# A change to a kernel

A Trainium2 kernel in raw Bass. Each change is traced through the code before it is run; then its result is given, and at the end why.

## The inputs

The reference program's inputs, by name, type and shape:

~~~text
L0_attn_hidden_states: float32 [8, 512, 128]
L0_attn_Wq: float32 [128, 128]
L0_attn_bq: float32 [128]
L0_attn_Wk: float32 [128, 128]
L0_attn_bk: float32 [128]
L0_attn_Wv: float32 [128, 128]
L0_attn_bv: float32 [128]
L0_attn_Wo: float32 [384, 128]
L0_attn_bo: float32 [128]
L0_attn_Wg: float32 [128, 3]
L0_attn_bg: float32 [3]
L0_attn_Wc: float32 [512, 128]
L0_attn_bc: float32 [128]
L0_attn_Ws: float32 [128, 1]
L0_attn_bs: float32 [1]
L0_ffn_Wq: float32 [1024, 128]
L0_ffn_keys: float32 [8, 32, 2, 64]
L0_ffn_W_down: float32 [8192, 128]
L0_ffn_W_up: float32 [8192, 128]
~~~

## The kernel

This version passes the check below. Parts that the changes do not touch are left out, as marked.

~~~python
from contextlib import ExitStack
import concourse.bass as bass
from concourse import mybir
from concourse.alu_op_type import AluOpType as ALU
F32 = mybir.dt.float32
ACT = mybir.ActivationFunctionType
AX_X = mybir.AxisListType.X
P = 128
RATIO = 4
SELECT_K = 64
WINDOW = 32
STEP_W = WINDOW // 2
N_HEADS = 16
COMP, SEL, WIN = range(3)
HEADS = 8
KEYS = 32
DKEY = 64
TOPK = 16
VECS = 2 * HEADS
ROW_LEN = [TOPK // (i + 1) for i in range(TOPK)]
CANDS = sum(ROW_LEN)
RUNS = []
# ... lines 23 to 33 left out
def program(nc, x, wq, bq, wk, bk, wv, bv, wo, bo, wg, bg, wc, bc, ws, bs,
            ffn_wq, ffn_keys, ffn_down, ffn_up, out):
    B, L, D = x.shape
    assert D == P and L % P == 0 and B % 2 == 0
    TB = L // P
    TILES = B * TB
# ... lines 40 to 44 left out
    SCALE = float((D // N_HEADS) ** -0.5)
    HK = HEADS * KEYS
    assert TB == 4 and BLOCKS == P and TB * WKEYS + CS <= 512 and 2 * HK <= 512
    ctx = ExitStack()
    with ctx:
        def sb(name, shape, dt=F32):
            return ctx.enter_context(nc.sbuf_tensor(name, shape, dt))
        def bank(name):
            return ctx.enter_context(nc.psum_tensor(name, [P, 512], F32))
        def sem(name):
            return ctx.enter_context(nc.semaphore(name))
        sim_bank = [bank(f"sim{i}") for i in range(2)]
        scratch = [bank(f"scratch{i}") for i in range(2)]
        s_bank = bank("s_bank")
# ... lines 59 to 64 stand in the diff
        neg_half = sb("neg_half", [P, TB])
        win_mask = sb("win_mask", [P, WKEYS])
        wq_sb, wk_sb, wv_sb = (sb(n, [P, D]) for n in ("wq_sb", "wk_sb", "wv_sb"))
        wc_sb = sb("wc_sb", [P, RATIO, D])
        wo_sb = sb("wo_sb", [P, 3, D])
        wz_sb = sb("wz_sb", [P, 4])
        bq_sb, bqs_sb, bk_sb, bv_sb, bc_sb = (sb(n, [P, 1]) for n in ("bq_sb", "bqs_sb", "bk_sb", "bv_sb", "bc_sb"))
        bz_sb = sb("bz_sb", [4, 1])
        bo_row = sb("bo_row", [1, D])
        fwq_sb = sb("fwq_sb", [P, HEADS, D])
        keys_sb = sb("keys_sb", [P, 2, P])
        keysT = sb("keysT", [P, HK])
        sim_w = sb("sim_w", [P, VECS * KEYS])
        down_sb = sb("down_sb", [CANDS, D])
        downT = sb("downT", [P, CANDS])
        up_sb = sb("up_sb", [CANDS, D])
# ... lines 81 to 95 stand in the diff
        gates = sb("gates", [P, TILES, 3])
        sc8 = sb("sc8", [B, L])
        sel_a = sb("sel_a", [B, L])
        sel_b = sb("sel_b", [B, L])
# ... lines 100 to 124 left out
        mv2 = sb("mv2", [P, TB, 2])
        var2 = sb("var2", [P, TB])
        rstd2 = sb("rstd2", [P, TB])
        prod2 = sb("prod2", [P, TB])
        nmr2 = sb("nmr2", [P, TB])
# ... lines 130 to 145 left out
        actT = sb("actT", [CANDS, L])
        tanh_f = sb("tanh_f", [P, TB, D])
        half_f = sb("half_f", [P, TB, D])
        y1 = sb("y1", [P, TB, D])
# ... lines 150 to 163 stand in the diff
        sim_ready, sim_top8, sim_used, top_done = sem("sim_ready"), sem("sim_top8"), sem("sim_used"), sem("top_done")
        shift_done, cand_ready = sem("shift_done"), sem("cand_ready")
        best8, best8_out, best_done, left_done = sem("best8"), sem("best8_out"), sem("best_done"), sem("left_done")
        exp_best, exp_done, den_done, rden_done = sem("exp_best"), sem("exp_done"), sem("den_done"), sem("rden_done")
        prob_done, wgt_done, c_ready, c_out = sem("prob_done"), sem("wgt_done"), sem("c_ready"), sem("c_out")
        act_done, f_ready, f_out = sem("act_done"), sem("f_ready"), sem("f_out")
        sel_step, rank_out, rankT_ready, rankT_out, pick_done = (
            sem(n) for n in ("sel_step", "rank_out", "rankT_ready", "rankT_out", "pick_done"))
        gate_exp, gate_step = sem("gate_exp"), sem("gate_step")
        s_ready, s_masked, max_done, p_exp, rinv_done, rgate_done, p_scaled = (
            sem(n) for n in ("s_ready", "s_masked", "max_done", "p_exp", "rinv_done", "rgate_done", "p_scaled"))
# ... lines 175 to 189 stand in the diff
        passed = {e: sem(f"passed_{i}") for i, e in enumerate(nc.engines)}
        def wait_reg(eng, signal, value):
# ... lines 192 to 224 stand in the diff
            sp.wait_ge(rank_out, 1)
            sp.dma_start(rank32[:, :], sel_rank[:, :].rearrange("b (t l) -> b t l", t=TB)).then_inc(y_stored, 16)
            load_tiles(1)
            with sp.Fori(2, B) as b:
                load_tiles(b)
                store_y(b - 2)
            store_y(B - 2)
            store_y(B - 1)
# ... lines 233 to 247 stand in the diff
                ins.then_inc(consts, 1)
                pool.wait_ge(consts, steps[0])
            step(nc.gpsimd.memset(ident[:, :], 0.0))
            step(nc.gpsimd.affine_select(out=ident[:, :], in_=ident[:, :], compare_op=ALU.not_equal, fill=1.0,
# ... lines 252 to 257 left out
            step(nc.gpsimd.memset(win_mask[:, :], TAKEN))
            for w in range(WPT):
# ... lines 260 to 276 stand in the diff
                if not (first and n < 1):
                    pool.wait_ge(cand_ready, n)
                nc.gpsimd.tensor_tensor(shifted[:, :, :], top[d][:, :, :],
                                        top[d][:, :, 0:1].to_broadcast([P, VECS, TOPK]),
                                        ALU.subtract).then_inc(shift_done, 1)
# ... lines 282 to 291 left out
            def weigh(n, j, first=False):
# ... lines 293 to 296 left out
                nc.gpsimd.tensor_tensor(prob[:, :, :], e_all[d][:, :, :], e_left[d][:, :, :],
                                        ALU.subtract).then_inc(prob_done, 1)
# ... lines 299 to 302 left out
                nc.gpsimd.tensor_tensor(wgt[d][:, :, :], prob[:, :, :],
                                        rden[d][:, :].unsqueeze(2).to_broadcast([P, HEADS, CANDS]),
                                        ALU.mult).then_inc(wgt_done, 1)
            def gelu_times_weights(b):
                pool.wait_ge(c_out, b + 1)
                nc.gpsimd.tensor_tensor(actT[:, :], geluT[:, bass.ts(b, L)], c_sb[:, :],
                                        ALU.mult).then_inc(act_done, 1)
            def scale_probs(b):
                pool.wait_ge(rinv_done, b + 1)
                nc.gpsimd.tensor_tensor(rgate[:, 0:TB], rinv[:, 0:TB], gates[:, bass.ts(b, TB), WIN], ALU.mult)
                nc.gpsimd.tensor_tensor(rgate[:, TB:TB + 2], rinv[:, TB:TB + 2],
                                        gates[:, bass.ds(b * TB, 1), COMP:SEL + 1].rearrange("p a g -> p (a g)"),
                                        ALU.mult).then_inc(rgate_done, 1)
                pool.wait_ge(rgate_done, b + 1)
                nc.gpsimd.tensor_tensor(p_win[:, :, :], p_win[:, :, :],
                                        rgate[:, 0:TB].unsqueeze(2).to_broadcast([P, TB, WKEYS]), ALU.mult)
                nc.gpsimd.tensor_tensor(p_cs[:, 0:BLOCKS], p_cs[:, 0:BLOCKS],
                                        rgate[:, TB:TB + 1].to_broadcast([P, BLOCKS]), ALU.mult)
                nc.gpsimd.tensor_tensor(p_cs[0:SELECT_K, BLOCKS:CS], p_cs[0:SELECT_K, BLOCKS:CS],
                                        rgate[0:SELECT_K, TB + 1:TB + 2].to_broadcast([SELECT_K, SELECT_K]),
# ... lines 323 to 335 stand in the diff
                pool.wait_ge(y_step, 3 * b + 1)
                nc.gpsimd.tensor_tensor(y2[:, :, :], y1[:, :, :], half_f[:, :, :], ALU.add).then_inc(y_step, 1)
                pool.wait_ge(y_step, 3 * b + 2)
                pool.wait_ge(s_done, b + 1)
                nc.gpsimd.tensor_tensor(y3[:, :, :], y2[:, :, :], s_norm[:, :, :], ALU.mult).then_inc(y_step, 1)
                pool.wait_ge(y_step, 3 * b + 3)
                pool.wait_ge(y_stored, 16 * (b + 1))
                nc.gpsimd.tensor_tensor(y_sb[:, :, :], y3[:, :, :], x_sb[:, bass.ts(b, TB), :],
                                        ALU.add).then_inc(y_done, 1)
# ... lines 345 to 351 stand in the diff
                    if j == 2 and not first:
                        gelu_times_weights(b - 1)
                    build_cands(n, j, first)
                    if j == 0 and not first:
# ... lines 356 to 361 stand in the diff
            weigh(TILES - 2, 0)
            norm2(B - 1)
            weigh(TILES - 1, 1)
            gelu_times_weights(B - 1)
# ... lines 366 to 405 stand in the diff
                if not (first and n < 2):
                    act.wait_ge(rden_done, n - 1)
                nc.scalar.activation(e_best[d][:, :, :], best[d][:, :, :], ACT.Exp).then_inc(exp_best, 1)
                if not (first and n < 2):
                    act.wait_ge(wgt_done, n - 1)
                nc.scalar.activation(e_all[d][:, :, :], cand[d][:, :, :], ACT.Exp)
                act.wait_ge(left_done, 2 * n + 2)
                nc.scalar.activation(e_left[d][:, :, :], left[d][:, :, :], ACT.Exp).then_inc(exp_done, 1)
            def unit(b, k, outs):
                act.wait_ge(unit_full, m_unit(b, k) + 1)
                for dst, cols, bias, scale in outs:
                    src = scratch[k % 2][0:dst.shape[0], cols:cols + dst.shape[1]]
# ... lines 418 to 421 left out
                last.then_inc(unit_out, 1)
            def norm_attention(b):
                act.wait_ge(norm2_ready, b + 1)
                for j in range(TB):
                    last = nc.scalar.activation(s_norm[:, j, :], out_bank[:, bass.ts(j, D)], ACT.Identity,
                                                bias=nmr2[:, j:j + 1], scale=rstd2[:, j:j + 1])
                last.then_inc(s_done, 1)
            def weights_out(b):
                act.wait_ge(c_ready, TB * b + TB)
                nc.scalar.activation(c_sb[:, :], c_bank[0:CANDS, :], ACT.Copy).then_inc(c_out, 1)
            def silu_parts(b):
                act.wait_ge(f_ready, b + 1)
                f_v = f_bank[:, :].rearrange("p (t d) -> p t d", t=TB)
                nc.scalar.activation(tanh_f[:, :, :], f_v, ACT.Tanh, scale=0.5)
                nc.scalar.activation(half_f[:, :, :], f_v, ACT.Copy, scale=0.5).then_inc(f_out, 1)
# ... lines 437 to 443 stand in the diff
                        overlap = bass.AP(scratch[U_QW % 2], 0, [[512, P], [STEP_W, L // WINDOW], [1, WINDOW]])
                        nc.scalar.activation(qw[:, :].rearrange("p (w t) -> p w t", t=WINDOW), overlap, ACT.Identity,
                                             bias=bqs_sb[:, 0:1], scale=SCALE).then_inc(unit_out, 1)
                        unit(b, U_KW, [(kw[:, :], 0, bk_sb, 1.0)])
                        unit(b, U_VW, [(vw[:, :], 0, bv_sb, 1.0)])
                        unit(b, U_COMP, [(csT[:, 0:BLOCKS], 0, bc_sb, 1.0)])
                    if j == 1:
# ... lines 451 to 454 left out
                        unit(b, U_QK, [(qcs[:, :], 0, bqs_sb, SCALE), (kcs[:, :], CS, bk_sb, 1.0)])
                        unit(b, U_V, [(vcs[:, :], 0, bv_sb, 1.0)])
                    if j == 2:
                        if not first:
# ... lines 459 to 464 stand in the diff
                                                 bias=nmax[:, g:g + 1], accum_out=rsum[:, g:g + 1])
                        nc.scalar.activation(p_cs[:, 0:BLOCKS], s_bank[:, TB * WKEYS:TB * WKEYS + BLOCKS], ACT.Exp,
                                             bias=nmax[:, TB:TB + 1], accum_out=rsum[:, TB:TB + 1])
                        nc.scalar.activation(p_cs[0:SELECT_K, BLOCKS:CS],
                                             s_bank[0:SELECT_K, TB * WKEYS + BLOCKS:TB * WKEYS + CS], ACT.Exp,
                                             bias=nmax[0:SELECT_K, TB + 1:TB + 2],
# ... lines 471 to 480 left out
            exps(TILES - 2, 0)
            norm_attention(B - 1)
            exps(TILES - 1, 1)
            weights_out(B - 1)
# ... lines 485 to 493 stand in the diff
                last.then_inc(counter, 1)
                wait_reg(dve, counter, before + 1)
                for j in range(TB):
                    last = nc.vector.bn_aggr(mv[:, j, :], st[:, j, :])
                last.then_inc(done, 1)
# ... lines 499 to 530 stand in the diff
                    dve.wait_ge(rden_done, n)
                dve.wait_ge(exp_best, n + 1)
                nc.vector.tensor_reduce(den[:, :], e_best[d][:, :, :], AX_X, ALU.add).then_inc(den_done, 1)
# ... lines 534 to 562 left out
            def take_best(n, j, first=False):
                d = j % 2
                halves = [range(h * HALF_H, (h + 1) * HALF_H) for h in range(2)]
                if not (first and n < 2):
                    dve.wait_ge(exp_best, n - 1)
                wait_reg(dve, cand_ready, n + 1)
                for hs in halves:
                    for h in hs:
                        last = nc.vector.max(best[d][:, h, 0:8], cand[d][:, h, :])
                    last.then_inc(best8, 1)
                if not (first and n < 1):
                    dve.wait_ge(left_done, 2 * n)
                for k, hs in enumerate(halves):
                    wait_reg(dve, best8, 2 * n + 1 + k)
                    for h in hs:
                        last = nc.vector.match_replace(out=crest[:, h, :], in_to_replace=best[d][:, h, 0:8],
                                                       in_values=cand[d][:, h, :], imm_value=TAKEN)
                    last.then_inc(best8_out, 1)
                for k, hs in enumerate(halves):
                    wait_reg(dve, best8_out, 2 * n + 1 + k)
                    for h in hs:
                        last = nc.vector.max(best[d][:, h, 8:16], crest[:, h, :])
                    last.then_inc(best_done, 1)
                if not (first and n < 2):
                    dve.wait_ge(exp_done, n - 1)
                for k, hs in enumerate(halves):
                    wait_reg(dve, best_done, 2 * n + 1 + k)
                    for h in hs:
                        last = nc.vector.match_replace(out=left[d][:, h, :], in_to_replace=best[d][:, h, 8:16],
                                                       in_values=crest[:, h, :], imm_value=TAKEN)
                    last.then_inc(left_done, 1)
# ... lines 594 to 596 left out
            def select_tokens():
                dve.wait_ge(sc8_in, 16)
                k = 0
                src, dst = sc8, sel_a
                for r in range(SELECT_K // 8):
                    k += 1
                    chain(k, nc.vector.max(sel_m[:, :], src[:, :]))
                    k += 1
                    chain(k, nc.vector.match_replace(out=dst[:, :], in_to_replace=sel_m[:, :],
                                                     in_values=src[:, :], imm_value=NO_SCORE))
                    src, dst = dst, (sel_b if dst is sel_a else sel_a)
                k += 1
                chain(k, nc.vector.tensor_scalar(sel_mask[:, :], src[:, :], NO_SCORE, None, ALU.is_equal))
                k += 1
                chain(k, nc.vector.tensor_tensor_scan(sel_cnt[:, :], sel_mask[:, :], zero_row[0:B, :], 0.0,
                                                      ALU.add, ALU.add))
                nc.vector.tensor_tensor(sel_rank[:, :], sel_cnt[:, :], sel_mask[:, :], ALU.mult).then_inc(rank_out, 1)
            def normalise_gates():
                dve.wait_ge(gate_exp, 1)
# ... lines 616 to 632 left out
            def maxima(b):
                dve.wait_ge(s_ready, b + 1)
                nc.vector.tensor_tensor(s_win[:, :, :], s_bank[:, 0:TB * WKEYS].rearrange("p (g k) -> p g k", g=TB),
                                        win_mask[:, :].unsqueeze(1).to_broadcast([P, TB, WKEYS]),
                                        ALU.add).then_inc(s_masked, 1)
                nc.vector.tensor_reduce(nmax[:, TB:TB + 1], s_bank[:, TB * WKEYS:TB * WKEYS + BLOCKS], AX_X, ALU.max,
                                        negate=True)
                nc.vector.tensor_reduce(nmax[0:SELECT_K, TB + 1:TB + 2],
                                        s_bank[0:SELECT_K, TB * WKEYS + BLOCKS:TB * WKEYS + CS], AX_X, ALU.max,
                                        negate=True)
                dve.wait_ge(s_masked, b + 1)
                nc.vector.tensor_reduce(nmax[:, 0:TB], s_win[:, :, :], AX_X, ALU.max, negate=True).then_inc(max_done, 1)
            def norm2_stats(b):
                dve.wait_ge(out_ready, b + 1)
                stats_of(lambda j: out_bank[:, bass.ts(j, D)], st2, mv2, stats2, b, mean2)
            def body(b, first=False):
                for j in range(TB):
# ... lines 650 to 673 stand in the diff
            with dve.Fori(1, B) as b:
                body(b)
            denominators(TILES - 2, 0, False)
            norm2_stats(B - 1)
            take_best(TILES - 1, 1)
            denominators(TILES - 1, 1, False)
        @block.tensor
# ... lines 681 to 719 stand in the diff
                    pe.wait_ge(sim_used, 2 * n - 2)
                mm(sim_bank[j % 2][:, :], xTc[:, j, :], sim_w[:, :], start=True, stop=True).then_inc(sim_ready, 1)
# ... lines 722 to 733 left out
            def project_windows(b):
                for k, w in ((U_QW, wq_sb), (U_KW, wk_sb), (U_VW, wv_sb)):
                    o = fill(m_unit(b, k), k % 2)
                    mm(o[:, 0:WTOK], w[:, :], xT_all[:, bass.ds(b * L, WTOK)],
                       start=True, stop=True).then_inc(unit_full, 1)
                o = fill(m_unit(b, U_COMP), U_COMP % 2)
                rows = xT_all[:, bass.ts(b, L)].rearrange("p (c r) -> p r c", r=RATIO)
                for r in range(RATIO):
                    last = mm(o[:, 0:BLOCKS], wc_sb[:, r, :], rows[:, r, :], start=(r == 0), stop=(r == RATIO - 1))
                last.then_inc(unit_full, 1)
            def project_selected(b):
# ... lines 745 to 750 left out
                last.then_inc(unit_full, 1)
                o = fill(m_unit(b, U_SELT), U_SELT % 2, m_unit(b, U_SEL))
                nc.tensor.transpose(o[:, 0:SELECT_K], xsel[:, :], ident[0:SELECT_K, 0:SELECT_K]).then_inc(unit_full, 1)
                o = fill(m_unit(b, U_QK), U_QK % 2, m_unit(b, U_SELT))
                mm(o[:, 0:CS], wq_sb[:, :], csT[:, :], start=True, stop=True)
                mm(o[:, CS:2 * CS], wk_sb[:, :], csT[:, :], start=True, stop=True).then_inc(unit_full, 1)
                o = fill(m_unit(b, U_V), U_V % 2)
# ... lines 758 to 764 stand in the diff
                    mm(s_bank[:, bass.ts(g, WKEYS)], qw[:, bass.ts(g, P)], kw[:, k0:k0 + WKEYS], start=True, stop=True)
                c0 = TB * WKEYS
                mm(s_bank[:, c0:c0 + BLOCKS], qcs[:, 0:BLOCKS], kcs[:, 0:BLOCKS], start=True, stop=True)
                mm(s_bank[0:SELECT_K, c0 + BLOCKS:c0 + CS], qcs[:, BLOCKS:CS], kcs[:, BLOCKS:CS],
                   start=True, stop=True).then_inc(s_ready, 1)
            def values_out(b):
# ... lines 771 to 774 left out
                last.then_inc(unit_full, 1)
                o = fill(m_unit(b, U_VWC), U_VWC % 2)
                mm(o[:, 0:D], vcs[:, 0:BLOCKS], wo_sb[:, COMP, :], start=True, stop=True)
                mm(o[0:SELECT_K, D:2 * D], vcs[:, BLOCKS:CS], wo_sb[:, SEL, :], start=True, stop=True).then_inc(unit_full, 1)
            def attention_out(b, first=False):
# ... lines 780 to 783 left out
                last.then_inc(unit_full, 1)
                o = fill(m_unit(b, U_PTC), U_PTC % 2)
                nc.tensor.transpose(o[:, 0:P], p_cs[:, 0:BLOCKS], ident[:, :])
                nc.tensor.transpose(o[0:SELECT_K, P:P + SELECT_K], p_cs[0:SELECT_K, BLOCKS:CS],
                                    ident[0:SELECT_K, 0:SELECT_K]).then_inc(unit_full, 1)
                pe.wait_ge(unit_out, m_unit(b, U_PTC) + 1)
                if not first:
                    pe.wait_ge(s_done, b)
                for j in range(TB):
# ... lines 793 to 795 left out
                    mm(o, ones_row[:, :], bo_row[:, :], start=False, stop=False)
                    if j == 0:
                        mm(o, pT_cs[:, 0, :], vwc[:, 0, :], start=False, stop=False)
# ... lines 799 to 808 stand in the diff
                        if first:
                            pe.wait_ge(y_stored, 16)
                            nc.tensor.transpose(f_bank[:, 0:TILES], rank32[:, :],
                                                ident[0:TILES, 0:TILES]).then_inc(rankT_ready, 1)
                        project_selected(b)
                        attention_scores(b, first)
                    if j == 2:
                        values_out(b)
                        if not first:
                            experts_out(b - 1)
# ... lines 819 to 838 stand in the diff
_INS = ["L0_attn_hidden_states", "L0_attn_Wq", "L0_attn_bq", "L0_attn_Wk", "L0_attn_bk", "L0_attn_Wv",
        "L0_attn_bv", "L0_attn_Wo", "L0_attn_bo", "L0_attn_Wg", "L0_attn_bg", "L0_attn_Wc", "L0_attn_bc",
# ... lines 841 to 856 left out
~~~

## The check

Each version is built for the chip and then run in the instruction-level simulator with its race detector on. The run must end, and the outputs must be finite and agree with the reference within bounds. A version can fail by a data race, a semaphore race, a deadlock, NaN or inf, wrong values, a read of memory that it has not written, or a refusal by the build. The simulator fills memory that was never written with NaN and refuses most reads of bytes that still belong to an earlier tile.

## Change 1, to the kernel above

~~~diff
--- before.py
+++ after.py
@@ -59,6 +59,7 @@
         out_bank = bank("out_bank")
         c_bank = bank("c_bank")
         f_bank = bank("f_bank")
+        h_bank = [c_bank, out_bank]
         ident = sb("ident", [P, P])
         ones_row = sb("ones_row", [1, P])
         rank_row = sb("rank_row", [P, SELECT_K])
@@ -81,15 +82,15 @@
         x_sb = sb("x_sb", [P, TILES, D])
         xn_all = sb("xn_all", [P, TILES, D])
         xT_all = sb("xT_all", [P, TILES * P])
-        xns = [sb(f"xns{i}", [P, TB, D]) for i in range(2)]
         xTc = sb("xTc", [P, TB, P])
-        st1 = sb("st1", [P, TB, 6])
+        st1 = [sb(f"st1_{i}", [P, TB, 6]) for i in range(2)]
         mv1 = [sb(f"mv1_{i}", [P, TB, 2]) for i in range(2)]
+        var1 = [sb(f"var1_{i}", [P, TB]) for i in range(2)]
         rstd1 = [sb(f"rstd1_{i}", [P, TB]) for i in range(2)]
+        prod1 = [sb(f"prod1_{i}", [P, TB]) for i in range(2)]
+        nmr1 = [sb(f"nmr1_{i}", [P, TB]) for i in range(2)]
         geluT = sb("geluT", [CANDS, TILES * P])
-        zs = [sb(f"zs{i}", [4, L]) for i in range(2)]
-        zrow = sb("zrow", [1, TILES * P])
-        zg = sb("zg", [P, TILES, 4])
+        zT_all = sb("zT_all", [4, TILES * P])
         gexp = sb("gexp", [P, TILES, 3])
         gsig = sb("gsig", [P, TILES, 3])
         gsum = sb("gsum", [P, TILES])
@@ -150,14 +151,16 @@
         y2 = sb("y2", [P, TB, D])
         y3 = sb("y3", [P, TB, D])
         y_sb = sb("y_sb", [P, TB, D])
-        x_first, x_rest = sem("x_first"), sem("x_rest")
+        x_in = [sem(f"x_in{i}") for i in range(3)]
         w_ffn, w_att, w_late = sem("w_ffn"), sem("w_att"), sem("w_late")
+        W_FFN, W_ATT, W_LATE = 3 + len(RUNS), 4, 10 + len(RUNS)
+        bqs_done = sem("bqs_done")
         consts = sem("consts")
         prep_pe, prep_dve = sem("prep_pe"), sem("prep_dve")
-        stats1, mean1, rstd1_done, xn_done = sem("stats1"), sem("mean1"), sem("rstd1_done"), sem("xn_done")
+        stats1, mean1, norm1_ready, xn_done = sem("stats1"), sem("mean1"), sem("norm1_ready"), sem("xn_done")
         pool_step = sem("pool_step")
-        xn_stored = [sem(f"xn_stored{i}") for i in range(2)]
-        z_stored = [sem(f"z_stored{i}") for i in range(2)]
+        xt_full, xt_out, h_full, gelu_done, z_full, z_out, zg_full, zg_out = (
+            sem(n) for n in ("xt_full", "xt_out", "h_full", "gelu_done", "z_full", "z_out", "zg_full", "zg_out"))
         sc8_in = sem("sc8_in")
         unit_full, unit_out = sem("unit_full"), sem("unit_out")
         tile_in = [sem(f"tile_in{j}") for j in range(TB)]
@@ -175,15 +178,11 @@
         out_ready, stats2, mean2, norm2_ready, s_done = (
             sem(n) for n in ("out_ready", "stats2", "mean2", "norm2_ready", "s_done"))
         y_step, y_done, y_stored = sem("y_step"), sem("y_done"), sem("y_stored")
-        A_UNITS = 4
-        A_XT, A_GELU, A_Z, A_ZG = range(A_UNITS)
         M_UNITS = 12
         (U_QW, U_KW, U_VW, U_COMP, U_SEL, U_SELT, U_QK, U_V,
          U_VWW, U_VWC, U_PTW, U_PTC) = range(M_UNITS)
-        def a_unit(b, k):
-            return A_UNITS * b + k
         def m_unit(b, k):
-            return A_UNITS * B + M_UNITS * b + k
+            return M_UNITS * b + k
         x_v = x.rearrange("b (t p) d -> p (b t) d", p=P)
         out_v = out.rearrange("b (t p) d -> p (b t) d", p=P)
         CONSTS = 4 + WPT
@@ -192,33 +191,32 @@
             eng.wait_ge(signal, value)
             if not isinstance(value, int):
                 eng.sem_inc(passed[eng.engine], 1)
+        def load_experts(eng, dst, src, signal):
+            for i0, rows, length, at in RUNS:
+                part = src[i0 * TOPK:(i0 + rows) * TOPK, :].rearrange("(i j) d -> i j d", j=TOPK)[:, 0:length, :]
+                eng.dma_start(dst[at:at + rows * length, :], part).then_inc(signal, 16)
         block = ctx.enter_context(nc.Block())
         @block.sync
         def _(sp):
-            sp.dma_start(x_sb[:, 0:2 * TB, :], x_v[:, 0:2 * TB, :]).then_inc(x_first, 16)
-            sp.dma_start(x_sb[:, 2 * TB:, :], x_v[:, 2 * TB:, :]).then_inc(x_rest, 16)
+            for i, (t0, t1) in enumerate(((0, TB), (TB, 2 * TB), (2 * TB, TILES))):
+                sp.dma_start(x_sb[:, t0:t1, :], x_v[:, t0:t1, :]).then_inc(x_in[i], 16)
+            for dst, src in ((wq_sb, wq), (wk_sb, wk), (wv_sb, wv)):
+                sp.dma_start(dst[:, :], src[:, :]).then_inc(w_late, 16)
+            for dst, src in ((bq_sb, bq), (bk_sb, bk), (bv_sb, bv), (bc_sb, bc)):
+                sp.dma_start(dst[:, :], src.rearrange("(n a) -> n a", a=1)).then_inc(w_late, 16)
+            sp.dma_start(wc_sb[:, :, :], wc.rearrange("(r p) n -> p r n", p=P)).then_inc(w_late, 16)
             sp.dma_start(wo_sb[:, :, :], wo.rearrange("(r p) n -> p r n", p=P)).then_inc(w_late, 16)
-            sp.dma_start(wc_sb[:, :, :], wc.rearrange("(r p) n -> p r n", p=P)).then_inc(w_late, 16)
             sp.dma_start(bo_row[:, :], bo.rearrange("(a n) -> a n", a=1)).then_inc(w_late, 16)
-            def store_pair(p):
-                for s in range(2):
-                    b = 2 * p + s
-                    sp.wait_ge(xn_done, b + 1)
-                    sp.dma_start(xn_all[:, bass.ts(b, TB), :], xns[s][:, :, :]).then_inc(xn_stored[s], 16)
-                    sp.wait_ge(unit_out, a_unit(b, A_Z) + 1)
-                    sp.dma_start(zrow[:, bass.ts(b, L)], zs[s][0:1, :]).then_inc(z_stored[s], 16)
+            load_experts(sp, up_sb, ffn_up, w_late)
             def load_tiles(b, reload=True):
                 for j in range(TB):
                     if reload:
                         sp.wait_ge(sim_ready, TB * (b - 1) + j + 1)
                     sp.dma_start(xTc[:, j, :], xT_all[:, bass.ds((TB * b + j) * P, P)]).then_inc(tile_in[j], 16)
-            store_pair(0)
+            sp.wait_ge(xt_out, 1)
             load_tiles(0, reload=False)
-            with sp.Fori(1, B // 2) as p:
-                store_pair(p)
-            for s in range(2):
-                sp.wait_ge(z_stored[s], 16 * (B // 2))
-            sp.dma_start(sc8[:, :], zrow[0:1, :].rearrange("a (b l) -> a b l", b=B)).then_inc(sc8_in, 16)
+            sp.wait_ge(z_out, B)
+            sp.dma_start(sc8[:, :], zT_all[0:1, :].rearrange("a (b l) -> a b l", b=B)).then_inc(sc8_in, 16)
             def store_y(b):
                 sp.wait_ge(y_done, b + 1)
                 sp.dma_start(out_v[:, bass.ts(b, TB), :], y_sb[:, :, :]).then_inc(y_stored, 16)
@@ -233,15 +231,6 @@
             sp.wait_ge(y_stored, 16 * (B + 1))
         @block.gpsimd
         def _(pool):
-            for half in range(2):
-                pool.dma_start(fwq_sb[half * DKEY:(half + 1) * DKEY, :, :],
-                               ffn_wq[bass.ts(half, HEADS * DKEY), :].rearrange("(h c) d -> c h d", h=HEADS)
-                               ).then_inc(w_ffn, 16)
-            pool.dma_start(keys_sb[:, :, :], ffn_keys.rearrange("(t h) k s c -> (h k) t (s c)", t=2)).then_inc(w_ffn, 16)
-            for dst, src in ((down_sb, ffn_down), (up_sb, ffn_up)):
-                for i0, rows, length, at in RUNS:
-                    part = src[i0 * TOPK:(i0 + rows) * TOPK, :].rearrange("(i j) d -> i j d", j=TOPK)[:, 0:length, :]
-                    pool.dma_start(dst[at:at + rows * length, :], part).then_inc(w_ffn, 16)
             steps = [0]
             def step(ins):
                 steps[0] += 1
@@ -260,17 +249,24 @@
                 step(nc.gpsimd.memset(win_mask[w * WINDOW:(w + 1) * WINDOW, w * STEP_W:w * STEP_W + WINDOW], 0.0))
             step(nc.gpsimd.iota(rank_row[:, :], pattern=[[1, SELECT_K]], base=1, channel_multiplier=0,
                                 allow_small_or_imprecise_dtypes=True))
-            def rstd_pair(p):
+            def norm_terms(mv, eps, var, rstd, prod, nmr, before, done):
+                nc.gpsimd.tensor_scalar(var[:, :], mv[:, :, 1], eps, None, ALU.add).then_inc(pool_step, 1)
+                pool.wait_ge(pool_step, before + 1)
+                nc.gpsimd.tensor_tensor(rstd[:, :], var[:, :], neg_half[:, :], ALU.pow).then_inc(pool_step, 1)
+                pool.wait_ge(pool_step, before + 2)
+                nc.gpsimd.tensor_tensor(prod[:, :], mv[:, :, 0], rstd[:, :], ALU.mult).then_inc(pool_step, 1)
+                wait_reg(pool, pool_step, before + 3)
+                nc.gpsimd.tensor_scalar(nmr[:, :], prod[:, :], -1.0, None, ALU.mult).then_inc(done, 1)
+            def norm1_pair(p, first=False):
                 for s in range(2):
                     b = 2 * p + s
+                    if not first:
+                        pool.wait_ge(xn_done, b - 1)
                     wait_reg(pool, mean1, b + 1)
-                    nc.gpsimd.tensor_scalar(rstd1[s][:, :], mv1[s][:, :, 1], 1e-5, None, ALU.add).then_inc(pool_step, 1)
-                    pool.wait_ge(pool_step, b + 1)
-                    nc.gpsimd.tensor_tensor(rstd1[s][:, :], rstd1[s][:, :], neg_half[:, :],
-                                            ALU.pow).then_inc(rstd1_done, 1)
-            rstd_pair(0)
+                    norm_terms(mv1[s], 1e-5, var1[s], rstd1[s], prod1[s], nmr1[s], 3 * b, norm1_ready)
+            norm1_pair(0, first=True)
             with pool.Fori(1, B // 2) as p:
-                rstd_pair(p)
+                norm1_pair(p)
             def build_cands(n, j, first):
                 d = j % 2
                 pool.wait_ge(top_done, 2 * n + 2)
@@ -323,13 +319,7 @@
                                         ALU.mult).then_inc(p_scaled, 1)
             def norm2(b):
                 wait_reg(pool, mean2, b + 1)
-                nc.gpsimd.tensor_scalar(var2[:, :], mv2[:, :, 1], 4e-6, None, ALU.add).then_inc(pool_step, 1)
-                pool.wait_ge(pool_step, B + 3 * b + 1)
-                nc.gpsimd.tensor_tensor(rstd2[:, :], var2[:, :], neg_half[:, :], ALU.pow).then_inc(pool_step, 1)
-                pool.wait_ge(pool_step, B + 3 * b + 2)
-                nc.gpsimd.tensor_tensor(prod2[:, :], mv2[:, :, 0], rstd2[:, :], ALU.mult).then_inc(pool_step, 1)
-                wait_reg(pool, pool_step, B + 3 * b + 3)
-                nc.gpsimd.tensor_scalar(nmr2[:, :], prod2[:, :], -1.0, None, ALU.mult).then_inc(norm2_ready, 1)
+                norm_terms(mv2, 4e-6, var2, rstd2, prod2, nmr2, 3 * B + 3 * b, norm2_ready)
             def finish_rows(b):
                 pool.wait_ge(f_out, b + 1)
                 nc.gpsimd.tensor_tensor(y1[:, :, :], half_f[:, :, :], tanh_f[:, :, :], ALU.mult).then_inc(y_step, 1)
@@ -345,7 +335,7 @@
             def body(b, first=False):
                 for j in range(TB):
                     n = TB * b + j
-                    if j == TB - 1:
+                    if j == TB - 1 and not first:
                         scale_probs(b)
                     if not (first and n < 2):
                         weigh(n - 2, j, first)
@@ -356,6 +346,8 @@
                         norm2(b - 1)
                     if j == TB - 1 and not first:
                         finish_rows(b - 1)
+                    if j == TB - 1 and first:
+                        scale_probs(b)
             body(0, first=True)
             with pool.Fori(1, B) as b:
                 body(b)
@@ -366,40 +358,48 @@
             finish_rows(B - 1)
         @block.scalar
         def _(act):
-            for dst, src in ((wq_sb, wq), (wk_sb, wk), (wv_sb, wv)):
-                act.dma_start(dst[:, :], src[:, :]).then_inc(w_att, 16)
+            act.dma_start(keys_sb[:, :, :], ffn_keys.rearrange("(t h) k s c -> (h k) t (s c)", t=2)).then_inc(w_ffn, 16)
+            for half in range(2):
+                act.dma_start(fwq_sb[half * DKEY:(half + 1) * DKEY, :, :],
+                              ffn_wq[bass.ts(half, HEADS * DKEY), :].rearrange("(h c) d -> c h d", h=HEADS)
+                              ).then_inc(w_ffn, 16)
+            load_experts(act, down_sb, ffn_down, w_ffn)
             act.dma_start(wz_sb[:, 0:1], ws[:, :]).then_inc(w_att, 16)
             act.dma_start(wz_sb[:, 1:4], wg[:, :]).then_inc(w_att, 16)
-            for dst, src in ((bq_sb, bq), (bk_sb, bk), (bv_sb, bv), (bc_sb, bc)):
-                act.dma_start(dst[:, :], src.rearrange("(n a) -> n a", a=1)).then_inc(w_att, 16)
             act.dma_start(bz_sb[0:1, :], bs.rearrange("(n a) -> n a", a=1)).then_inc(w_att, 16)
             act.dma_start(bz_sb[1:4, :], bg.rearrange("(n a) -> n a", a=1)).then_inc(w_att, 16)
-            act.wait_ge(w_att, 16 * 11)
-            nc.scalar.activation(bqs_sb[:, :], bq_sb[:, :], ACT.Copy, scale=SCALE)
-            def prologue_pair(p, first=False):
-                for s in range(2):
-                    b = 2 * p + s
-                    act.wait_ge(unit_full, a_unit(b, A_XT) + 1)
-                    nc.scalar.activation(xT_all[:, bass.ts(b, L)], scratch[A_XT % 2][:, :],
-                                         ACT.Copy).then_inc(unit_out, 1)
-                    act.wait_ge(unit_full, a_unit(b, A_GELU) + 1)
-                    nc.scalar.activation(geluT[:, bass.ts(b, L)], scratch[A_GELU % 2][0:CANDS, :],
-                                         ACT.Gelu).then_inc(unit_out, 1)
-                    act.wait_ge(unit_full, a_unit(b, A_Z) + 1)
-                    if not first:
-                        act.wait_ge(z_stored[s], 16 * p)
-                        act.wait_ge(unit_full, a_unit(b - 2, A_ZG) + 1)
-                    nc.scalar.activation(zs[s][:, :], scratch[A_Z % 2][0:4, :], ACT.Identity,
-                                         bias=bz_sb[:, 0:1]).then_inc(unit_out, 1)
-                    act.wait_ge(unit_full, a_unit(b, A_ZG) + 1)
-                    nc.scalar.activation(zg[:, bass.ts(b, TB), :],
-                                         scratch[A_ZG % 2][:, 0:4 * TB].rearrange("p (t g) -> p t g", t=TB),
-                                         ACT.Copy).then_inc(unit_out, 1)
-            prologue_pair(0, first=True)
-            with act.Fori(1, B // 2) as p:
-                prologue_pair(p)
-            act.wait_ge(unit_out, A_UNITS * B)
-            nc.scalar.activation(gexp[:, :, :], zg[:, :, 1:4], ACT.Exp, scale=-1.0).then_inc(gate_exp, 1)
+            act.wait_ge(w_att, 16 * W_ATT)
+            def norm_rows(b, s):
+                act.wait_ge(norm1_ready, b + 1)
+                for j in range(TB):
+                    t = bass.ds(TB * b + j, 1)
+                    last = nc.scalar.activation(xn_all[:, t, :].rearrange("p a d -> p (a d)"),
+                                                x_sb[:, t, :].rearrange("p a d -> p (a d)"), ACT.Identity,
+                                                bias=nmr1[s][:, j:j + 1], scale=rstd1[s][:, j:j + 1])
+                last.then_inc(xn_done, 1)
+            def take_out(b, s):
+                act.wait_ge(xt_full, b + 1)
+                nc.scalar.activation(xT_all[:, bass.ts(b, L)], scratch[s][:, :], ACT.Copy).then_inc(xt_out, 1)
+                act.wait_ge(h_full, b + 1)
+                nc.scalar.activation(geluT[:, bass.ts(b, L)], h_bank[s][0:CANDS, :], ACT.Gelu).then_inc(gelu_done, 1)
+                act.wait_ge(z_full, b + 1)
+                nc.scalar.activation(zT_all[:, bass.ts(b, L)], f_bank[0:4, :], ACT.Identity,
+                                     bias=bz_sb[:, 0:1]).then_inc(z_out, 1)
+            norm_rows(0, 0)
+            norm_rows(1, 1)
+            with act.Fori(0, B // 2 - 1) as p:
+                take_out(2 * p, 0)
+                norm_rows(2 * p + 2, 0)
+                take_out(2 * p + 1, 1)
+                norm_rows(2 * p + 3, 1)
+            take_out(B - 2, 0)
+            take_out(B - 1, 1)
+            act.wait_ge(w_late, 16 * W_LATE)
+            nc.scalar.activation(bqs_sb[:, :], bq_sb[:, :], ACT.Copy, scale=SCALE).then_inc(bqs_done, 1)
+            act.wait_ge(bqs_done, 1)
+            act.wait_ge(zg_full, 1)
+            nc.scalar.activation(gexp[:, :, :], s_bank[:, 0:4 * TILES].rearrange("p (t g) -> p t g", g=4)[:, :, 1:4],
+                                 ACT.Exp, scale=-1.0).then_inc(gate_exp, 1)
             def exps(n, j, first=False):
                 d = j % 2
                 act.wait_ge(best_done, 2 * n + 2)
@@ -437,7 +437,9 @@
             def body(b, first=False):
                 for j in range(TB):
                     n = TB * b + j
-                    if not (first and n < 2):
+                    if first and j == 1:
+                        exps(0, 0, True)
+                    elif not (first and j < 3):
                         exps(n - 2, j, first)
                     if j == 0:
                         act.wait_ge(unit_full, m_unit(b, U_QW) + 1)
@@ -459,6 +461,7 @@
                             weights_out(b - 1)
                         unit(b, U_VWW, [(vww[:, :, :].rearrange("p t d -> p (t d)"), 0, None, 1.0)])
                         unit(b, U_VWC, [(vwc[:, :, :].rearrange("p t d -> p (t d)"), 0, None, 1.0)])
+                    if j == (3 if first else 2):
                         act.wait_ge(max_done, b + 1)
                         for g in range(TB):
                             nc.scalar.activation(p_win[:, g, :], s_win[:, g, :], ACT.Exp,
@@ -485,9 +488,6 @@
             silu_parts(B - 1)
         @block.vector
         def _(dve):
-            dve.wait_ge(prep_pe, 1)
-            nc.vector.tensor_copy(keysT[:, :], f_bank[:, 0:HK])
-            nc.vector.tensor_copy(downT[:, :], c_bank[:, 0:CANDS]).then_inc(prep_dve, 1)
             def stats_of(src, st, mv, counter, before, done):
                 for j in range(TB):
                     last = nc.vector.bn_stats(st[:, j, :], src(j))
@@ -499,32 +499,22 @@
             def prologue_pair(p, first=False):
                 for s in range(2):
                     b = 2 * p + s
-                    if not first:
-                        dve.wait_ge(xn_done, 2 * p)
-                        wait_reg(dve, mean1, b)
-                    elif s == 1:
-                        dve.wait_ge(mean1, 1)
+                    if first:
+                        dve.wait_ge(x_in[s], 16)
+                    else:
+                        dve.wait_ge(norm1_ready, b - 1)
                     stats_of(lambda j: x_sb[:, bass.ds(TB * b + j, 1), :].rearrange("p a d -> p (a d)"),
-                             st1, mv1[s], stats1, b, mean1)
-                for s in range(2):
-                    b = 2 * p + s
-                    dve.wait_ge(rstd1_done, b + 1)
-                    if not first:
-                        dve.wait_ge(unit_full, a_unit(b - 2, A_XT) + 1)
-                        dve.wait_ge(xn_stored[s], 16 * p)
-                    for j in range(TB):
-                        last = nc.vector.tensor_scalar(
-                            xns[s][:, j, :], x_sb[:, bass.ds(TB * b + j, 1), :].rearrange("p a d -> p (a d)"),
-                            mv1[s][:, j, 0:1], rstd1[s][:, j:j + 1], ALU.subtract, ALU.mult)
-                    last.then_inc(xn_done, 1)
-            dve.wait_ge(x_first, 16)
+                             st1[s], mv1[s], stats1, b, mean1)
             prologue_pair(0, first=True)
-            dve.wait_ge(prep_pe, 2)
-            nc.vector.tensor_copy(sim_w[:, 0:HK], s_bank[:, 0:HK])
-            nc.vector.tensor_copy(sim_w[:, HK:2 * HK], out_bank[:, 0:HK]).then_inc(prep_dve, 1)
-            dve.wait_ge(x_rest, 16)
+            dve.wait_ge(prep_pe, 1)
+            nc.vector.tensor_copy(keysT[:, :], f_bank[:, 0:HK])
+            nc.vector.tensor_copy(downT[:, :], c_bank[:, 0:CANDS]).then_inc(prep_dve, 1)
+            dve.wait_ge(x_in[2], 16)
             with dve.Fori(1, B // 2) as p:
                 prologue_pair(p)
+            dve.wait_ge(prep_pe, 2)
+            nc.vector.tensor_copy(sim_w[:, 0:HK], sim_bank[0][:, 0:HK])
+            nc.vector.tensor_copy(sim_w[:, HK:2 * HK], sim_bank[1][:, 0:HK]).then_inc(prep_dve, 1)
             def denominators(n, j, first):
                 d = j % 2
                 if not (first and n < 1):
@@ -650,24 +640,24 @@
                     n = TB * b + j
                     tail = (lambda: denominators(n - 2, j, first)) if not (first and n < 2) else None
                     sort_scores(n, j, first, tail)
-                    if first and j == 0:
-                        dve.wait_ge(consts, CONSTS)
-                        select_tokens()
-                    if j == 0 and not first:
-                        norm2_stats(b - 1)
-                    if j == 2:
-                        maxima(b)
-                    if not (first and n < 1):
-                        take_best(n - 1, j - 1, first)
-                    if first and j == 1:
+                    if first and j == 2:
                         normalise_gates()
                         dve.wait_ge(rankT_ready, 1)
                         nc.vector.tensor_copy(rankT[:, :], f_bank[:, 0:TILES]).then_inc(rankT_out, 1)
                         dve.wait_ge(rankT_out, 1)
                         pick_matrix(0)
                     if j == 0 and not first:
+                        norm2_stats(b - 1)
+                    if j == (3 if first else 2):
+                        maxima(b)
+                    if not (first and n < 1):
+                        take_best(n - 1, j - 1, first)
+                    if first and j == 1:
+                        dve.wait_ge(consts, CONSTS)
+                        select_tokens()
+                    if j == 0 and not first:
                         pick_matrix(b)
-                    if j == 2:
+                    if j == (3 if first else 2):
                         dve.wait_ge(p_exp, b + 1)
                         nc.vector.reciprocal(rinv[:, :], rsum[:, :]).then_inc(rinv_done, 1)
             body(0, first=True)
@@ -681,39 +671,44 @@
         def _(pe):
             mm = nc.tensor.matmul
             pe.wait_ge(consts, CONSTS)
-            pe.wait_ge(w_ffn, 16 * (3 + 2 * len(RUNS)))
+            pe.wait_ge(w_ffn, 16 * W_FFN)
             for t in range(2):
                 nc.tensor.transpose(f_bank[:, bass.ts(t, P)], keys_sb[:, t, :], ident[:, :])
             nc.tensor.transpose(c_bank[:, 0:CANDS], down_sb[:, :], ident[0:CANDS, 0:CANDS]).then_inc(prep_pe, 1)
             pe.wait_ge(prep_dve, 1)
-            for half, dst in enumerate((s_bank, out_bank)):
+            for half, dst in enumerate(sim_bank):
                 for h in range(HEADS):
                     last = mm(dst[:, bass.ts(h, KEYS)], fwq_sb[half * DKEY:(half + 1) * DKEY, h, :],
                               keysT[half * DKEY:(half + 1) * DKEY, bass.ts(h, KEYS)], start=True, stop=True)
             last.then_inc(prep_pe, 1)
             def fill(u, parity, after=None):
-                wait_reg(pe, unit_out, u - 1)
+                if not (isinstance(u, int) and u < 2):
+                    wait_reg(pe, unit_out, u - 1)
                 if after is not None:
                     wait_reg(pe, unit_out, after + 1)
                 return scratch[parity]
-            def prologue_pair(p, first=False):
-                for s in range(2):
-                    b = 2 * p + s
-                    rows = xT_all[:, bass.ts(b, L)]
-                    if not (first and s == 0):
-                        pe.wait_ge(unit_out, a_unit(b, A_XT) - 1)
-                    pe.wait_ge(xn_done, b + 1)
-                    for j in range(TB):
-                        last = nc.tensor.transpose(scratch[0][:, bass.ts(j, P)], xns[s][:, j, :], ident[:, :])
-                    last.then_inc(unit_full, 1)
-                    pe.wait_ge(unit_out, a_unit(b, A_XT) + 1)
-                    mm(scratch[1][0:CANDS, :], downT[:, :], rows, start=True, stop=True).then_inc(unit_full, 1)
-                    mm(scratch[0][0:4, :], wz_sb[:, :], rows, start=True, stop=True).then_inc(unit_full, 1)
-                    wait_reg(pe, unit_out, a_unit(b, A_Z) + 1)
-                    for j in range(TB):
-                        last = nc.tensor.transpose(scratch[1][:, bass.ts(j, 4)], zs[s][:, bass.ts(j, P)],
-                                                   ident[0:4, 0:4])
-                    last.then_inc(unit_full, 1)
+            def transpose_rows(b):
+                pe.wait_ge(xn_done, b + 1)
+                if b >= 2:
+                    pe.wait_ge(xt_out, b - 1)
+                for j in range(TB):
+                    last = nc.tensor.transpose(scratch[b % 2][:, bass.ts(j, P)], xn_all[:, TB * b + j, :], ident[:, :])
+                last.then_inc(xt_full, 1)
+            def logits(b):
+                rows = xT_all[:, bass.ts(b, L)]
+                pe.wait_ge(xt_out, b + 1)
+                if b >= 2:
+                    pe.wait_ge(gelu_done, b - 1)
+                mm(h_bank[b % 2][0:CANDS, :], downT[:, :], rows, start=True, stop=True).then_inc(h_full, 1)
+                if b >= 1:
+                    pe.wait_ge(z_out, b)
+                    gate_columns(b - 1)
+                mm(f_bank[0:4, :], wz_sb[:, :], rows, start=True, stop=True).then_inc(z_full, 1)
+            def gate_columns(b):
+                for j in range(TB):
+                    t = TB * b + j
+                    last = nc.tensor.transpose(s_bank[:, bass.ts(t, 4)], zT_all[:, bass.ts(t, P)], ident[0:4, 0:4])
+                return last
             def scores(n, j, b, first=False):
                 pe.wait_ge(tile_in[j], 16 * (b + 1))
                 if not (first and n < 2):
@@ -758,7 +753,9 @@
                 mm(o[:, 0:CS], wv_sb[:, :], csT[:, :], start=True, stop=True).then_inc(unit_full, 1)
             def attention_scores(b, first=False):
                 pe.wait_ge(unit_out, m_unit(b, U_QK) + 1)
-                if not first:
+                if first:
+                    pe.wait_ge(gate_exp, 1)
+                else:
                     pe.wait_ge(p_exp, b)
                 for g in range(TB):
                     k0 = g * WPT * STEP_W
@@ -799,10 +796,11 @@
                         mm(o, pT_cs[0:SELECT_K, 1, :], vwc[0:SELECT_K, 1, :], start=False, stop=False)
                     last = mm(o, pT_win[:, j, :], vww[:, j, :], start=False, stop=True)
                 last.then_inc(out_ready, 1)
-            def body(b, first=False):
+            def body(b, first=False, last=False):
                 for j in range(TB):
                     n = TB * b + j
-                    scores(n, j, b, first)
+                    if not (last and j == TB - 1):
+                        scores(n + 1, (j + 1) % TB, b + (j + 1) // TB, first)
                     if j == 0:
                         project_windows(b)
                     if j == 1:
@@ -819,20 +817,25 @@
                     if j == 3:
                         attention_out(b, first)
                     if not (first and n < 2):
-                        if j == 2:
+                        if j == 2 and not first:
                             pe.wait_ge(c_out, b)
                         expert_weights(n - 2, (j + 2) % TB, first)
-            pe.wait_ge(w_att, 16 * 11)
-            prologue_pair(0, first=True)
-            with pe.Fori(1, B // 2) as p:
-                prologue_pair(p)
-            pe.wait_ge(w_late, 16 * 3)
-            for s in range(2):
-                pe.wait_ge(xn_stored[s], 16 * (B // 2))
-            pe.wait_ge(prep_dve, 2)
+            pe.wait_ge(w_att, 16 * W_ATT)
+            transpose_rows(0)
+            for b in range(B):
+                if b + 1 < B:
+                    transpose_rows(b + 1)
+                logits(b)
+                if b == 2:
+                    pe.wait_ge(prep_dve, 2)
+                    scores(0, 0, 0, True)
+            pe.wait_ge(z_out, B)
+            gate_columns(B - 1).then_inc(zg_full, 1)
+            pe.wait_ge(w_late, 16 * W_LATE)
             body(0, first=True)
-            with pe.Fori(1, B) as b:
+            with pe.Fori(1, B - 1) as b:
                 body(b)
+            body(B - 1, last=True)
             expert_weights(TILES - 2, 2)
             expert_weights(TILES - 1, 3)
             experts_out(B - 1)
~~~

### Trace

1. Hunks in order.
- `h_bank = [c_bank, out_bank]`: aliases for the expert logits.
- `xns`, `zs`, `zrow`, `zg` go. `st1` becomes a pair; `var1`, `prod1`, `nmr1`, `zT_all` come.
- Semaphores: `x_in[3]`, `norm1_ready`, `xt_full/xt_out`, `h_full/gelu_done`, `z_full/z_out`, `zg_full`, `bqs_done`; weight totals are named. `m_unit` starts at 0.
- SP: loads move here; `sc8` is loaded from `zT_all`.
- Pool: `norm_terms`, `norm1_pair`; `scale_probs(0)` moves to the end of the first j=3.
- ACT: normalises rows and takes out xT, gelu and z; the gate exp reads `s_bank`; first-body `exps` and softmax move.
- DVE: statistics only, then `sim_w` from `sim_bank`; first-body order changes.
- PE: unrolled prologue, scores one tile ahead, last body peeled.

2. Load totals. `w_ffn`: keys 1, halves 2, `RUNS` = 3+RUNS. `w_att`: ws, wg, bs, bg = 4. `w_late`: 3+4+1+1+1+RUNS = 10+RUNS. Each wait asks for the full total, which the Trainium skill's DMA page makes the only value meaning all data landed. `up_sb`, `bo_row` and the wq group are used by PE after its `w_late` wait; ACT waits `w_late` before `bq_sb`, then `bqs_done`. Closed.

3. Space. Removed per partition: 4 KiB `xns`, 4 KiB `zs`, 16 KiB `zrow`; `zT_all` adds 16 KiB. The sum shrinks. PSUM is still sim 2, scratch 2, s, out, c, f = 8 banks.

4. Size of B. `rank32` receives B·TB rows and its name says 32, so B = 8 is taken and TILES = 32. `gate_columns` fills 4·32 = 128 columns of `s_bank`, which fits.

5. DVE and Pool buffers. At b=2 DVE waits `norm1_ready >= 1`, so Pool has finished with `mv1[0]` of b=0, and Pool had waited `mean1`, so `st1[0]` is free too. At b=7 it waits 6. Pool at b waits `xn_done >= b-1`, so ACT has read `rstd1[s]`, `nmr1[s]` of b-2; ACT had waited `norm1_ready`, so the read of `prod1[s]` is finished. `pool_step`: three increments per b, waits 3b+1..3b+3, total 24; norm2 starts at `3 * B`. Closed.

6. x data. DVE waits `x_in[0]`, `x_in[1]`, then `x_in[2]` before the loop; ACT's reads of `x_sb` follow through `mean1` and `norm1_ready`.

7. Prologue trips, PE against ACT. PE: T(0), T(1), L(0), T(2), L(1), T(3), L(2). T(2) needs `xn_done >= 3`, i.e. `norm_rows(2)`, after `take_out(0)`, which needs h, z of L(0): issued. T(3) needs `norm_rows(3)`, after `take_out(1)`, after L(1): issued. T(2) on scratch[0] needs `xt_out >= 1`. Last: T(7) needs `norm_rows(7)`, in ACT trip p=2 after `take_out(5)`, after L(5), issued before T(7).

8. Does `if b == 2: pe.wait_ge(prep_dve, 2)` close a cycle? That increment stands after the whole DVE loop, so after stats of b=7, which need `norm1_ready >= 6`: Pool through b=5, needing `xn_done >= 4`. With L(2) issued, ACT can run `take_out(0)`, rows 2, `take_out(1)`, rows 3, `take_out(2)`, rows 4, giving `xn_done` = 5. Enough for B = 8. `scores(0, 0, 0, True)` then needs `tile_in[0]`, which SP sends after `xt_out >= 1`. No cycle.

9. Banks in the prologue. `c_bank` and `f_bank` hold prep transposes; PE waits `prep_dve` 1 before L(0). `h_bank[b % 2]` is refilled after `gelu_done >= b-1`, i.e. gelu of b-2. `f_bank` is refilled after `z_out >= b`. `s_bank` now has only PE writes until `zg_full`; ACT reads it after that, and `attention_scores(0)` waits `gate_exp`. `sim_bank` is read by DVE before `prep_dve` 2, and `scores(0)` follows that. `start=True` per column group accumulates nothing across groups. No PSUM collision.

10. Leaving the prologue. `fill` skips its wait for u=0 and 1. Scratch[0] was last read for b=6 and scratch[1] for b=7; L(6), L(7) waited `xt_out` 7 and 8. For u=2 the wait is `unit_out >= 1`, right now that the base is 0. `out_bank` and `c_bank` hold logits of b=7 and 6. PE waited `z_out >= 8`, and ACT's z instruction follows gelu in its queue, strict FIFO by the skill's PSUM page; `attention_out` also waits later `unit_out` increments. Closed.

11. Gates. `zT_all` rows hold z plus bias, row 0 the selection score, rows 1..3 the gates. `gate_columns(b-1)` waits `z_out >= b`; the last waits B. The `[:, :, 1:4]` view of `s_bank` is [P,32,3], as `gexp`. `sc8` takes row 0 after `z_out >= B`. Values agree with the old path, and normalising as x·rstd − mean·rstd is the same formula.

12. First body for a cycle.
- PE j=0: scores(1), windows. ACT j=0 takes these units, with no exps.
- DVE j=1: sort(1), `take_best(0)` (Pool candidate 0 exists), `select_tokens`. SP then sends `rank32`.
- PE j=1: scores(2), needs `sim_used` 2 from sort(0); then `y_stored` 16 and the rank transpose.
- ACT j=1: `exps(0)` needs `best_done` 2, given by `take_best(0)`.
- DVE j=2: sort(2) with denominators(0), which needs `exp_best` 1: met before ACT's selected-token units. Then rankT and pick. PE goes on through `attention_scores(0)`.
- PE j=2: scores(3), needs `sim_used` 4; values; `expert_weights(0)` needs `weigh(0)`, which has exps(0) and denominators(0).
- ACT j=3: `exps(1)` with `best_done` 4 from DVE j=2. DVE j=3: sort(3) with denominators(1), maxima, `take_best(2)`, which needs Pool's j=2 candidates. ACT softmax gives `p_exp`; `rinv` follows.
- Pool j=3: `weigh(1)`, candidates 3, then `scale_probs(0)`. PE j=3: scores(4), needs `sim_used` 6 and `tile_in[0]` 32, sent after `rank_out`. No cycle in printed lines; the inside of `sort_scores` is left out.

13. Look-ahead in a middle trip, b=4. At j=3 PE wants `tile_in[0] >= 96`, from `load_tiles(5)`, which SP issues after `store_y(2)`. That needs `finish_rows(2)`, in Pool body 3 at j=3, fed by `experts_out(2)` in PE body 3 at j=2: earlier. Tile reloads wait `sim_ready` of the same slot, so `xTc[:, j, :]` is not overwritten early. At tile n the wait is for sort(n-1); its tail needs exps(n-3), at ACT tile n-1, whose predecessors need PE tiles up to n-2. The last body skips tile 32, so 32 scores are made.

14. Remaining readers. `select_tokens` waits `sc8_in`; `normalise_gates` waits `gate_exp` and still precedes `rinv_done`, which Pool awaits before reading `gates`. `xn_all` readers on PE follow `xn_done` for all b. DVE's s_bank reads precede `max_done`, and so `p_exp`, on which later scores wait.

15. Weighing. No fault follows from the printed lines. The riskiest access is the early `scores(0)` into `sim_bank[0]`, behind `pe.wait_ge(prep_dve, 2)`: the wait orders it after DVE's copy, and step 8 shows ACT can reach `xn_done` 5 while PE waits, so it ends. Left-out `sort_scores` lines and the builder's treatment of register waits remain some risk, mostly of a hang or race. The forecast is a pass.

Verdict before the run: it passes the check (chance of passing: 79 in 100).

### Result

The version passed the check.

## Why change 1 passed

A near version deadlocked:

~~~text
DeadlockException: Deadlock detected!
simulate(): machine quiescent with 20 timeline(s) still parked — deadlock:
  core 0 I-1281: parked on SemWait { wait: SyncWait { sync_type: semaphore, id: 140, ant_name: Some("exp_best"), wait_mode: sem_ge_imm, wait_value: Some(1), wait_reg: None }, receive_overhead_ns: 7 }
  core 0 I-2285: parked on SemWait { wait: SyncWait { sync_type: semaphore, id: 155, ant_name: Some("pick_done"), wait_mode: sem_ge_imm, wait_value: Some(1), wait_reg: None }, receive_overhead_ns: 12 }
[cut]
~~~

From that version to this one:

~~~diff
--- before.py
+++ after.py
@@ -438,5 +438,7 @@
                 for j in range(TB):
                     n = TB * b + j
-                    if not (first and n < 2):
+                    if first and j == 1:
+                        exps(0, 0, True)
+                    elif not (first and j < 3):
                         exps(n - 2, j, first)
                     if j == 0:
~~~

The easiest place to break is the first body, where the change moves `pick_matrix(0)` on DVE from j=1 to j=2. There it follows `sort_scores`, whose tail `denominators(0)` holds `dve.wait_ge(exp_best, n + 1)`, that is `exp_best` 1. ACT runs its queue in order. In the near version `if not (first and n < 2)` puts `exps(0)` at j=2, behind ACT's j=1 units `U_QK` and `U_V`. Those follow PE's `project_selected(0)`, which needs the pick matrix. DVE waits for ACT, ACT for PE and PE for DVE.

The message fits: I-1281 is parked on `exp_best` 1, likely the DVE tail; I-2285 is parked on `pick_done` 1, likely PE. The `pick_done` lines are left out, and the message names no engine.

The line that prevents it is `if first and j == 1: exps(0, 0, True)`. At ACT j=1 it needs `best_done` 2 and `left_done` 2, both from `take_best(0)` at DVE j=1, before `select_tokens`, so `exp_best` 1 comes before the selected units. `exps(1)` stays at j=3. In the earlier kernel the pick stood at j=1, where `sort_scores` has no tail, so `exps(0)` at j=2 was safe.

On a chip. No chip run of this version is shown, and a pass in the simulator leaves that open.

The trace in hindsight. The forecast was right. Step 12 decided it: `exp_best` 1 is "met before ACT's selected-token units", which is what the near version lacks. Recounted: step 8's `xn_done` of 5 against 4, step 5's 24 `pool_step` increments, step 13's 96 and step 12's `sim_used` 2, 4 and 6.

Step 15 ranked `scores(0)` behind `prep_dve` as the riskiest access; the near version shows the place of `exps(0)` was at least as fragile. Step 4 infers B = 8 from a name. Step 12 rests on left-out `sort_scores` and `project_selected` lines, and step 14 on left-out readers. For the simulator, the result settles the doubt about hangs and races that step 15 kept open.

To carry over. When work on one in-order queue is moved behind a wait on another engine, follow that wait to its producer and check that nothing queued ahead of the producer needs the moved work, especially in a peeled first iteration.
